# A change to a kernel

A Trainium2 kernel in raw Bass. Each change is traced through the code before it is run; then its result is given, and at the end why.

## The inputs

From the reference program:

~~~python
kernel_name = 'mk_lm_tower_d4_tok_ids256_r4_b9722d'
~~~

The reference program's inputs, by name, type and shape:

~~~text
x: int32 [4, 512]
mask_BSS_b0_1: bool [4, 512, 512]
fside_BSS_rel_dist: float32 [4, 512, 512]
L0_tok_atom_embed: float32 [100, 64]
L0_tok_neighbor_embed: float32 [100, 64]
L0_tok_w_rd: float32 [64]
L0_tok_w1: float32 [128, 64]
L0_tok_b1: float32 [64]
L0_tok_gamma: float32 [64]
L0_tok_beta: float32 [64]
L0_tok_w2: float32 [64, 64]
L0_tok_b2: float32 [64]
L0_attn_Wks: float32 [8, 64, 32]
L0_attn_Wqs: float32 [8, 64, 32]
L0_attn_Wvs: float32 [8, 64, 64]
L0_attn_Wo: float32 [8, 64, 64]
L0_ffn_gate_w: float32 [64, 16]
L0_ffn_gate_b: float32 [16]
L0_ffn_w1: float32 [16, 64, 128]
L0_ffn_b1: float32 [16, 128]
L0_ffn_w2: float32 [16, 128, 64]
L0_ffn_b2: float32 [16, 64]
L0_ffn_gamma: float32 [64]
L0_ffn_beta: float32 [64]
L1_attn_Wq: float32 [64, 64]
L1_attn_Wk: float32 [64, 64]
L1_attn_Wv: float32 [64, 64]
L1_ffn_W_gat: float32 [64, 16]
L1_ffn_att_src: float32 [4, 4]
L1_ffn_att_dst: float32 [4, 4]
L1_ffn_b_gat: float32 [16]
L1_ffn_ln_gamma: float32 [16]
L1_ffn_ln_beta: float32 [16]
L1_ffn_W1: float32 [4, 64, 128]
L1_ffn_b1: float32 [4, 128]
L1_ffn_W2: float32 [4, 128, 64]
L1_ffn_b2: float32 [4, 64]
L1_ffn_edge_index: int32 [2, 262144]
L2_attn_W_qkv: float32 [192, 64]
L2_attn_b_qkv: float32 [192]
L2_attn_kln_w: float32 [16, 1, 4]
L2_attn_kln_b: float32 [16, 1, 4]
L2_attn_vln_w: float32 [16, 1, 4]
L2_attn_vln_b: float32 [16, 1, 4]
L2_attn_W_proj: float32 [64, 64]
L2_attn_b_proj: float32 [64]
L2_ffn_router_w: float32 [8, 64]
L2_ffn_w1: float32 [8, 64, 64]
L2_ffn_b1: float32 [8, 64]
L2_ffn_w2: float32 [8, 64, 64]
L2_ffn_b2: float32 [8, 64]
L3_attn_Q: float32 [8, 32, 64]
L3_attn_K: float32 [8, 32, 64]
L3_attn_VO: float32 [8, 64, 64]
L3_ffn_ln1_w: float32 [64]
L3_ffn_ln2_w: float32 [64]
L3_ffn_wq: float32 [64, 64]
L3_ffn_wk: float32 [32, 64]
L3_ffn_wv: float32 [32, 64]
L3_ffn_wo: float32 [64, 64]
L3_ffn_router_w: float32 [8, 64]
L3_ffn_w1: float32 [8, 170, 64]
L3_ffn_w2: float32 [8, 64, 170]
L3_ffn_w3: float32 [8, 170, 64]
~~~

## The kernel

This version passes the check below. Parts that the changes do not touch are left out, as marked.

~~~python
from contextlib import ExitStack, contextmanager
import numpy as np
import concourse.bass as bass
from concourse import mybir
F32 = mybir.dt.float32
BF16 = mybir.dt.bfloat16
I32 = mybir.dt.int32
F8 = mybir.dt.float8e5
U8 = mybir.dt.uint8
U32 = mybir.dt.uint32
ALU = mybir.AluOpType
ACT = mybir.ActivationFunctionType
AX = mybir.AxisListType
P = 128
B, S, D = 4, 512, 64
NT = B * S // P
TB = S // P
N = B * S
ATOMS = 100
# ... lines 20 to 25 left out
        self.sem = ctx.enter_context(nc.semaphore(name))
# ... lines 27 to 75 left out
def _program(nc, T, out, ctx):
# ... lines 77 to 106 left out
    XT2 = sb("XT2", [P, N])
# ... lines 108 to 117 left out
    KEYS, EDGE = 2136, 6144
    late = sb("late", [P, KEYS + EDGE])
# ... lines 120 to 122 left out
    for group, a, end in ((last_weights, 0, KEYS), (late_weights, KEYS, KEYS + EDGE)):
        for n in group:
            rows, cols = T["w_" + n].shape
            W["w_" + n] = late[0:rows, a:a + cols]
# ... lines 127 to 221 left out
    arena = sb("arena", [P, 16384])
    def part(at, shape, dt=F32, rows=P):
        words = int(np.prod(shape)) * (1 if dt == U8 else 4) // 4
        v = arena[0:rows, at:at + words]
        if dt != F32:
            v = v.bitcast(dt)
        names = "abcdef"[:len(shape)]
        if len(shape) > 1:
            v = v.rearrange(f"p ({' '.join(names)}) -> p {' '.join(names)}", **{n: k for n, k in zip(names, shape)})
        return v
    identh = sb("identh", [P, P], BF16)
    causalh = sb("causalh", [P, 2, P], BF16)
    QT = part(0, [3, S])
    KT = part(1536, [3, S])
    PT = part(3072, [2, 2, 2, S])
    CT = part(7168, [2, S])
    MT = part(8192, [2, S // 2]).bitcast(BF16)
    M3 = part(8704, [2, TB, P // 2]).bitcast(BF16)
    XO = part(9216, [NT, D])
    ON = part(10240, [2, 2, TB * D])
    RS = part(11264, [2, S])
    VO = part(12288, [4, D + 1])
# ... lines 244 to 265 left out
    def softmax_attention(nh, G, batch, project, vo_src, vo_of, values, dst, scale, ones=1.0, causal=False, rope=None):
# ... lines 267 to 310 left out
        with nc.Block() as block:
            @block.tensor
            def _(eng):
# ... lines 314 to 326 left out
                def rows(s):
# ... lines 328 to 390 left out
                for s in range(TB):
                    rows(s)
                maxima(0)
                if TB < U:
                    rows(TB)
                for s in range(U + 1):
# ... lines 397 to 407 left out
                    if s + ahead < U:
                        rows(s + ahead)
# ... lines 410 to 429 left out
                    nc.scalar.copy(MT[:, g % 2, :], PSh[:, bank(("T", g, 0)), 0:S]).then_inc(max_ready.sem, 1)
# ... lines 431 to 554 left out
    AT = part(3072, [2, 2, TB, P])
    KK = part(5120, [TB - 1, P])
    SS = part(5504, [TB - 1, D])
    EE = part(5696, [2, S])
# ... lines 559 to 795 left out
    GT2 = sb("GT2", [P, N], BF16)
    HM = part(4608, [2, S])
    HA = part(0, [3, S])
    HG = part(1536, [4, S])
    OT = part(3584, [2, S])
# ... lines 801 to 809 left out
    def experts(E, T, rows, w1, w2, act_fn, gate, base, dst, b1=None, w3=None, b2=None, store=False, aside=None):
# ... lines 811 to 822 left out
        with nc.Block() as block:
# ... lines 824 to 835 left out
            def _(eng):
                def up(n):
# ... lines 838 to 843 left out
                    ins = nc.tensor.matmul(PS[0:rows, up_bank(n), :], w1(i)[r], XT2[r, b * S:(b + 1) * S], start=True, stop=True)
                    if w3:
                        ins = nc.tensor.matmul(PS[0:rows, w3_bank(n), :], w3(i)[r], XT2[r, b * S:(b + 1) * S], start=True, stop=True)
# ... lines 847 to 855 left out
                def down(n):
# ... lines 857 to 865 left out
                    nc.tensor.matmul(PS[half(i), out_bank(b), :], w2(i), HG[0:rows, n % 4, :],
# ... lines 867 to 884 left out
            def _(eng):
                for n in range(U + LAG):
                    if n < U:
# ... lines 888 to 892 left out
                            else:
                                eng.wait_ge(gated_done.sem, k0 + n - 2)
                        bias = b1(i) if b1 else 0.0
                        nc.scalar.activation(HA[0:rows, n % 3, :], PS[0:rows, up_bank(n), :], act_fn, bias=bias).then_inc(hidden_done.sem, 1)
                    if n >= 3 and n - 3 < U and tiles[n - 3][1] == T - 1:
                        b = tiles[n - 3][0]
                        eng.wait_ge(down_done.sem, d0 + (b + 1) * T)
                        if b >= 2:
                            eng.wait_ge(turned_done.sem, t0 + b - 1)
                        nc.scalar.copy(OT[:, b % 2, :], PS[:, out_bank(b), :]).then_inc(out_copied.sem, 1)
            @block.vector
            def _(eng):
                for n in range(U + LAG + 2):
                    if n < U:
                        eng.wait_ge(hidden_done.sem, h0 + n + 1)
                        if w3:
                            ha = HA[0:rows, n % 3, :]
                            if n >= 2:
                                eng.wait_ge(gated_done.sem, k0 + n - 1)
                            nc.vector.tensor_tensor(HM[0:rows, n % 2, :], ha, PS[0:rows, w3_bank(n), :], ALU.mult).then_inc(mixed_done.sem, 1)
                            eng.wait_ge(mixed_done.sem, m0 + n + 1)
                            ha = HM[0:rows, n % 2, :]
                        else:
                            ha = HA[0:rows, n % 3, :]
                        eng.wait_ge(gates_done.sem, g0 + n + 1)
                        if n >= 4:
                            eng.wait_ge(down_done.sem, d0 + n - 3)
                        nc.vector.tensor_tensor(HG[0:rows, n % 4, :], ha, PS[0:rows, gate_bank(n), :], ALU.mult).then_inc(gated_done.sem, 1)
                    if LAG + 1 <= n < U + LAG + 1 and tiles[n - LAG - 1][1] == T - 1:
                        b = tiles[n - LAG - 1][0]
                        y = slice(b * TB, (b + 1) * TB)
                        eng.wait_ge(turned_done.sem, t0 + b + 1)
                        nc.vector.tensor_tensor(dst[:, y, :], PS[:, out_bank(b), 0:TB * D].rearrange("p (t d) -> p t d", d=D), base[:, y, :], ALU.add).then_inc(out_added.sem, 1)
                eng.wait_ge(out_added.sem, a0 + B)
        for signal, k in ((up_done, U), (gates_done, U), (down_done, U), (turned_done, B), (hidden_done, U), (mixed_done, U if w3 else 0),
                          (gated_done, U), (out_copied, B), (out_added, B)):
            signal.count += k
    def bins_folded(eng):
        done = [0]
        def step(ins):
            ins.then_inc(folded.sem, 1)
            done[0] += 1
        def settled():
            eng.wait_ge(folded.sem, done[0])
        v = nc.gpsimd
        step(v.tensor_scalar(whole_counts, counted_sets[:], ROUND, None, ALU.add))
        settled()
        step(v.tensor_scalar(whole_counts, whole_counts, -ROUND, None, ALU.add))
        settled()
        step(v.tensor_tensor(fine_counts, counted_sets[:], whole_counts, ALU.subtract))
        settled()
        n = 2 * SETS
        while n:
            for x in (whole_counts, fine_counts):
                step(v.tensor_tensor(x[:, 0:n], x[:, 0:n], x[:, n:2 * n], ALU.add))
            settled()
            n //= 2
        for level, x, by in ((0, fine_counts, 1024.0), (1, whole_counts, 0.25)):
            for z in range(2):
                step(v.tensor_scalar(bins[:].rearrange("p (z b x l y) -> p z l x y b", z=2, b=4, x=2, l=2)[:, z, level],
                                     x[:, 0].rearrange("p (z x y b) -> p z x y b", z=2, x=2, y=2)[:, z], by, None, ALU.mult))
        settled()
    def features(w, srcs_T, dst, scale=None, bias=None):
        rows = dst.shape[0]
        with stage(pe=4, act=4) as (block, tallies):
            @block.tensor
            def _(eng):
                pe, _, _, _ = tallies()
                for c in range(4):
                    terms = w(c) if callable(w) else [(w, srcs_T[:, c * S:(c + 1) * S])]
                    for j, (l, r) in enumerate(terms):
                        ins = nc.tensor.matmul(PS[0:rows, c, :], l, r, start=(j == 0), stop=(j == len(terms) - 1))
                    ins.then_inc(pe.up(), 1)
            @block.scalar
            def _(eng):
                pe, act, _, _ = tallies()
                for c in range(4):
                    eng.wait_ge(tensor_done.sem, pe.at(c + 1))
                    nc.scalar.activation(dst[:, c * S:(c + 1) * S], PS[0:rows, c, :], ACT.Identity,
                                         bias=0.0 if bias is None else bias, scale=1.0 if scale is None else scale).then_inc(act.up(), 1)
# ... lines 973 to 980 stand in the diff
    R = sb("R", [P, NT, D])
    KVm = sb("KVm", [D, B, D])
    MV = sb("MV", [D, 8 * D])
    notident = sb("notident", [P, P])
    w = lambda n: W["w_" + n][:]
    row = lambda n: W["r_" + n][:]
    NF = XT
    EPP = EDGES // P
    LOWS, HIGHS = 64, 32
    CH = 128
    NCH, Q = EPP // CH, CH // 4
    GROUP = 16
    SETS = EPP // (4 * 4 * GROUP)
    WORDS = (LOWS // 2 + HIGHS) // 4
    ROUND = 1.5 * 2.0 ** 25
    GONE = -1.0e9
    edge_src = late[:, KEYS:KEYS + EPP].bitcast(I32)
    edge_dst = late[:, KEYS + EPP:KEYS + 2 * EPP].bitcast(I32)
    spell = lambda k: late[:, KEYS + WORDS * CH * k:KEYS + WORDS * CH * (k + 1)]
    words = [spell(k).bitcast(I32).rearrange("p (g n) -> p g n", g=Q) for k in range(3)]
    low_words = [x[:, :, 0:32].rearrange("p g (e z s) -> p z g e s", e=4, z=2) for x in words]
    high_words = [x[:, :, 32:64].rearrange("p g (e w) -> p g e w", e=4) for x in words]
    spelt = [spell(k).bitcast(F8).rearrange("p (g n) -> p g n", g=Q) for k in range(3)]
    key = late[:, 0:EPP]
    clamped = XT2[:].bitcast(I32)
    powers = part(10240, [3, EPP], I32)
    lows, high = powers[:, 0:2], powers[:, 2]
    alive = R[:].rearrange("p a b -> p (a b)").bitcast(BF16)
    one = sb("one", [P, 1], I32)
    COLS = EPP + 224
    drawn_keys = part(12800, [COLS])
    peak = sb("peak", [P, 8])
    hits = sb("hits", [P, NT])
    counted_sets = sb("counted_sets", [P, 2 * SETS * GROUP // 8, 32])
    whole_counts = tA[:].rearrange("p a b -> p (a b)").rearrange("p (g n) -> p g n", n=32)
    fine_counts = tB[:].rearrange("p a b -> p (a b)").rearrange("p (g n) -> p g n", n=32)
    bins = sb("bins", [P, LOWS])
    edges_in = Signal(ctx, nc, "edges_in")
    first_in = Signal(ctx, nc, "first_in")
    mask_in = Signal(ctx, nc, "mask_in")
    rel_in = [Signal(ctx, nc, "rel_in%d" % b) for b in range(B)]
    rest_in = Signal(ctx, nc, "rest_in")
    late_in = Signal(ctx, nc, "late_in")
    last_in = Signal(ctx, nc, "last_in")
    made = Signal(ctx, nc, "constants_made")
    keyed = Signal(ctx, nc, "edges_keyed")
    one_made = Signal(ctx, nc, "one_made")
    ids_hot = Signal(ctx, nc, "ids_hot")
    rel_masked = Signal(ctx, nc, "rel_masked")
    embedded = Signal(ctx, nc, "embedded")
    embed_out = Signal(ctx, nc, "embed_out")
    near_done = Signal(ctx, nc, "near_done")
    near_out = Signal(ctx, nc, "near_out")
    near_summed = Signal(ctx, nc, "near_summed")
    near_copied = Signal(ctx, nc, "near_copied")
    joint_done = Signal(ctx, nc, "joint_done")
    joint_out = Signal(ctx, nc, "joint_out")
    spread_out = Signal(ctx, nc, "spread_out")
    rooted = Signal(ctx, nc, "rooted")
    lit = Signal(ctx, nc, "lit")
    lit_turned = Signal(ctx, nc, "lit_turned")
    lit_copied = Signal(ctx, nc, "lit_copied")
    token_done = Signal(ctx, nc, "token_done")
    token_out = Signal(ctx, nc, "token_out")
    words_ready = Signal(ctx, nc, "words_ready")
    binned = Signal(ctx, nc, "binned")
    binned_out = Signal(ctx, nc, "binned_out")
    folded = Signal(ctx, nc, "bins_folded")
    drawn = Signal(ctx, nc, "drawn")
    FIRST = ["w_atom_embed", "w_neighbor_embed", "w_w_rd", "w_tok_w1a", "w_tok_w1b", "w_tok_w2", "r_tok_b1", "r_tok_gamma", "r_tok_beta", "r_tok_b2",
             "w_f0_b2", "w_f1_b2", "w_f2_b2"]
    LATE = ["w_" + n for n in late_weights]
    LAST = ["w_" + n for n in last_weights]
    REST = [n for n in W if n not in FIRST + LATE + LAST]
    held = lambda n: T[n] if n.startswith("w_") else T[n].partition_broadcast(P)
    by_batch = lambda t, b: t[:, b * TB:(b + 1) * TB]
    def opening():
        with nc.Block() as block:
            @block.sync
            def _(eng):
# ... lines 1061 to 1067 stand in the diff
                    eng.dma_start(W[n][:], held(n)).then_inc(rest_in.sem, 16)
                eng.wait_ge(rest_in.sem, 16 * len(REST))
            @block.gpsimd
            def _(eng):
                v = nc.gpsimd
                eng.wait_ge(first_in.sem, 16 * (2 + len(FIRST)))
                v.tensor_copy(identh[:], ident).then_inc(made.sem, 1)
                v.tensor_scalar(notident[:], ident, -1.0, 1.0, ALU.mult, ALU.add).then_inc(made.sem, 1)
                v.tensor_copy(pickh[:], C["pick"]).then_inc(made.sem, 1)
                v.tensor_copy(causalh[:, 0, :], C["causal"]).then_inc(made.sem, 1)
                v.tensor_scalar(causalh[:, 1, :], C["lower"], -1.0, -NEG, ALU.add, ALU.mult).then_inc(made.sem, 1)
                n_made = 5
                for n in range(3):
                    rest = W["w_f%d_b2" % n][:]
                    for k in range(3):
                        v.tensor_copy(b2h[:, n, k, :], rest).then_inc(made.sem, 1)
                        n_made += 1
                        if k < 2:
                            eng.wait_ge(made.sem, n_made)
                            v.tensor_tensor(b2rest[:, n, :], rest, b2h[:, n, k, :], ALU.subtract).then_inc(made.sem, 1)
                            n_made += 1
                            eng.wait_ge(made.sem, n_made)
                            rest = b2rest[:, n, :]
                v.memset(G3[:], 0.0).then_inc(made.sem, 1)
                eng.wait_ge(words_ready.sem, NCH)
                v.memset(drawn_keys, GONE).then_inc(made.sem, 1)
            @block.vector
            def _(eng):
                v = nc.vector
                top = float(2 ** 22)
                def keyed_step(ins, k):
                    ins.then_inc(keyed.sem, 1)
                    eng.wait_ge(keyed.sem, k)
# ... lines 1101 to 1106 stand in the diff
                                        ALU.logical_shift_left if shift >= 0 else ALU.logical_shift_right, ALU.bitwise_and)
                    for w in range(8):
                        ins = v.tensor_scalar(high_words[k % 3][..., w], high[:, at].rearrange("p (g e) -> p g e", e=4), 6 - w if w <= 6 else 1, 0x40404040,
                                              ALU.logical_shift_left if w <= 6 else ALU.logical_shift_right, ALU.bitwise_and)
                    ins.then_inc(words_ready.sem, 1)
                def mask(b):
                    eng.wait_ge(rel_in[b].sem, 16)
                    x = by_batch(REL, b)
                    v.scalar_tensor_tensor(out=x, in0=by_batch(ADJ, b), scalar=0.0, in1=x, op0=ALU.not_equal, op1=ALU.mult).then_inc(rel_masked.sem, 1)
                    eng.wait_ge(rel_masked.sem, 2 * b + 1)
                    for j in range(TB):
                        y = REL[:, b * TB + j, j * P:(j + 1) * P]
                        ins = v.tensor_tensor(y, y, notident[:], ALU.mult)
                    ins.then_inc(rel_masked.sem, 1)
                def joined(c):
                    tiles = slice(c * 8, (c + 1) * 8)
                    eng.wait_ge(joint_done.sem, c + 1)
                    v.tensor_tensor(Y[:, tiles, :], PS[:, 4 + c, :].rearrange("p (t n) -> p t n", n=D), bc(row("tok_b1"), 1, 8), ALU.add).then_inc(joint_out.sem, 1)
                def tokens(c):
                    tiles = slice(c * 8, (c + 1) * 8)
                    eng.wait_ge(token_done.sem, c + 1)
                    v.tensor_tensor(H[:, tiles, :], PS[:, 4 + c, :].rearrange("p (t n) -> p t n", n=D), bc(row("tok_b2"), 1, 8), ALU.add).then_inc(token_out.sem, 1)
                v.memset(one[:], 1).then_inc(one_made.sem, 1)
                eng.wait_ge(edges_in.sem, 32)
                keyed_step(v.tensor_scalar(clamped, edge_src, float(N - 1), None, ALU.is_ge), 1)
                keyed_step(v.scalar_tensor_tensor(out=key, in0=edge_dst, scalar=-float(N), in1=edge_src, op0=ALU.mult, op1=ALU.subtract), 2)
                keyed_step(v.scalar_tensor_tensor(out=key, in0=clamped, scalar=-16.0 * top, in1=key, op0=ALU.mult, op1=ALU.add), 3)
                eng.wait_ge(first_in.sem, 16 * (2 + len(FIRST)))
                v.tensor_scalar(OH[:], ids[:], C["col"][0:ATOMS], None, ALU.is_equal).then_inc(ids_hot.sem, 1)
                keyed_step(v.tensor_scalar(high, edge_dst, 6, None, ALU.logical_shift_right), 4)
                keyed_step(v.tensor_tensor(high, clamped, high, ALU.logical_shift_left), 5)
                eng.wait_ge(one_made.sem, 1)
# ... lines 1139 to 1145 stand in the diff
                eng.wait_ge(mask_in.sem, 16)
                eng.wait_ge(made.sem, 2)
# ... lines 1148 to 1174 stand in the diff
                v.tensor_tensor(X[:], tA[:], bc(st[:, 3, :], 2, D), ALU.mult).then_inc(spread_out.sem, 1)
                eng.wait_ge(spread_out.sem, 8)
# ... lines 1177 to 1188 stand in the diff
                def bin_chunk(k):
                    eng.wait_ge(words_ready.sem, k + 1)
                    m = k // 2
                    if k % 2 == 0 and m >= 2:
                        eng.wait_ge(binned_out.sem, 4 * (m - 1))
                    for g in range(Q):
                        n = (k % 2 * Q + g) // GROUP
                        ins = nc.tensor.matmul(PS[:, 6 + m % 2, n * P:(n + 1) * P], spelt[k % 3][:, g, P:2 * P], spelt[k % 3][:, g, 0:P],
                                               start=g % GROUP == 0, stop=g % GROUP == GROUP - 1)
                    ins.then_inc(binned.sem, 1)
                def near_sum(b, j):
                    if j == 0:
                        eng.wait_ge(near_out.sem, b // 2 + 1)
                        eng.wait_ge(rel_masked.sem, 2 * b + 2)
                        eng.wait_ge(embed_out.sem, b + 1)
                    ins = nc.tensor.matmul(PS[0:D, b, :], NB[:, b * TB + j, :], REL[:, b * TB + j, :], start=j == 0, stop=j == TB - 1)
                    if j == TB - 1:
                        ins.then_inc(near_summed.sem, 1)
                def joint(t):
                    if t % TB == 0:
                        eng.wait_ge(near_copied.sem, t // TB + 1)
                    if t % 8 == 0:
                        eng.wait_ge(near_out.sem, t // 8 + 1)
                    o = PS[:, 4 + t // 8, (t % 8) * D:(t % 8 + 1) * D]
                    nc.tensor.matmul(o, ET[:, t * P:(t + 1) * P], w("tok_w1a"), start=True, stop=False)
                    ins = nc.tensor.matmul(o, NF[:, t * P:(t + 1) * P], w("tok_w1b"), start=False, stop=True)
                    if t % 8 == 7:
                        ins.then_inc(joint_done.sem, 1)
                def turn(t):
                    if t == 0:
                        eng.wait_ge(lit.sem, 1)
                    if t % TB == 0:
                        eng.wait_ge(near_copied.sem, t // TB + 1)
                    ins = nc.tensor.transpose(PS[0:D, t // TB, (t % TB) * P:(t % TB + 1) * P], X[:, t, :], ident)
                    if t % TB == TB - 1:
                        ins.then_inc(lit_turned.sem, 1)
                def token(t):
                    if t % TB == 0:
                        eng.wait_ge(lit_copied.sem, t // TB + 1)
                    if t % 8 == 0:
                        eng.wait_ge(joint_out.sem, t // 8 + 1)
                    ins = nc.tensor.matmul(PS[:, 4 + t // 8, (t % 8) * D:(t % 8 + 1) * D], XT[:, t * P:(t + 1) * P], w("tok_w2"), start=True, stop=True)
                    if t % 8 == 7:
                        ins.then_inc(token_done.sem, 1)
                eng.wait_ge(first_in.sem, 16 * (2 + len(FIRST)))
                eng.wait_ge(ids_hot.sem, 1)
                for c in range(4):
                    nc.tensor.matmul(PS[0:D, c, :], w("atom_embed"), OH[:, c * S:(c + 1) * S], start=True, stop=True).then_inc(embedded.sem, 1)
                for t in range(NT):
                    ins = nc.tensor.matmul(PS[:, 4 + t // 8, (t % 8) * D:(t % 8 + 1) * D], OH[:, t * P:(t + 1) * P], w("neighbor_embed"), start=True, stop=True)
                    if t % 8 == 7:
                        ins.then_inc(near_done.sem, 1)
                bin_chunk(0)
                for b in range(B):
                    for j in range(TB):
                        near_sum(b, j)
                    bin_chunk(1 + b)
                for t in range(8):
                    joint(t)
# ... lines 1248 to 1271 stand in the diff
                for c in range(2):
                    eng.wait_ge(near_done.sem, c + 1)
                    nc.scalar.copy(NB[:, c * 8:(c + 1) * 8, :], PS[:, 4 + c, :].rearrange("p (t n) -> p t n", n=D)).then_inc(near_out.sem, 1)
                eng.wait_ge(keyed.sem, 5)
                def bins_out(m):
                    eng.wait_ge(binned.sem, 2 * m + 2)
                    for e in range(4):
                        own = slice(32 * e, 32 * e + 32)
                        nc.scalar.copy(counted_sets[own, 4 * m:4 * m + 4], PS[own, 6 + m % 2, :].rearrange("p (g n) -> p g n", n=P)[:, :, own]).then_inc(binned_out.sem, 1)
                for b in range(B):
                    eng.wait_ge(near_summed.sem, b + 1)
                    nc.scalar.activation(NF[:, b * S:(b + 1) * S], PS[0:D, b, :], ACT.Identity, bias=0.0, scale=w("w_rd")).then_inc(near_copied.sem, 1)
                    if b % 2 == 0:
                        bins_out(b // 2)
                bins_out(2)
                eng.wait_ge(spread_out.sem, 6)
                nc.scalar.activation(st[:, 3, :], st[:, 2, :], ACT.Sqrt).then_inc(rooted.sem, 1)
                bins_out(3)
                eng.wait_ge(spread_out.sem, 10)
                nc.scalar.activation(X[:], X[:], ACT.Silu).then_inc(lit.sem, 1)
                for c in range(4):
                    eng.wait_ge(lit_turned.sem, c + 1)
                    nc.scalar.copy(XT[:, c * S:(c + 1) * S], PS[0:D, c, :]).then_inc(lit_copied.sem, 1)
                    if c == 1:
                        bins_out(4)
                for m in range(5, SETS):
                    bins_out(m)
                eng.wait_ge(binned_out.sem, 4 * SETS)
    opening()
    picked = lambda e, n: pickh[:, e:e + 1].to_broadcast([P, n])
    one_gate = lambda e: [(slice(0, P), picked(e, P))]
    norm_steps = [Signal(ctx, nc, "norm_steps_q%d" % q) for q in range(4)]
    norm_roots = [Signal(ctx, nc, "norm_squares_and_roots_q%d" % q) for q in range(4)]
    gate_steps = [Signal(ctx, nc, "gate_steps_h%d" % h) for h in range(2)]
    gate_exps = [Signal(ctx, nc, "gate_exps_h%d" % h) for h in range(2)]
    weights_scaled = Signal(ctx, nc, "weights_scaled")
    products_done = Signal(ctx, nc, "products_done")
    products_copied = Signal(ctx, nc, "products_copied")
    tiles_turned = Signal(ctx, nc, "tiles_turned")
    turned_copied = Signal(ctx, nc, "turned_copied")
    quarter_projected = Signal(ctx, nc, "quarter_projected")
    projection_out = Signal(ctx, nc, "projection_out")
    quarter_gates = Signal(ctx, nc, "quarter_gates_turned")
    gates_copied = Signal(ctx, nc, "gates_copied")
    class Norm:
        def __init__(self, src, dst, eps=LN_EPS, center=True, gamma=None, beta=None, plus=None):
            self.src, self.dst, self.eps, self.center, self.gamma, self.beta, self.plus = src, dst, eps, center, gamma, beta, plus
            self.done = (5 if center else 3) + (gamma is not None) + (beta is not None)
            self.steps = self.done + (plus is not None)
    def entry(norms=(), turned=None, proj=(), gates=None, products=None, scales=(), late=False, aside=None):
        quarter = lambda q: slice(q * TB, (q + 1) * TB)
        first = [sum(m.steps for m in norms[:i]) for i in range(len(norms))]
        NS = sum(m.steps for m in norms)
        nv, na = [s.count for s in norm_steps], [s.count for s in norm_roots]
        gv, ga = [s.count for s in gate_steps], [s.count for s in gate_exps]
        p0, c0 = products_done.count, products_copied.count
        t0, x0, q0, o0 = tiles_turned.count, turned_copied.count, quarter_projected.count, projection_out.count
        y0, z0, w0 = quarter_gates.count, gates_copied.count, weights_scaled.count
        rows = None if turned is None else turned.shape[0]
        out = norms[-1].dst if norms else None
        ready = first[-1] + norms[-1].done if norms else 0
        when = [{}, {}]
        place = lambda j, t, n: PS[:, 4 + 2 * j + t // 8, t % 8 * proj[j][1]:(t % 8 + n) * proj[j][1]]
        with nc.Block() as block:
            if aside is not None:
                @block.gpsimd
                def _(eng):
                    aside(eng)
            if late:
                @block.sync
                def _(eng):
                    eng.wait_ge(late_in.sem, 16 * len(LATE))
            @block.vector
            def _(eng):
                v = nc.vector
                def norm(m, i, q):
                    own, tq = norm_steps[q], quarter(q)
                    base = nv[q] + first[norms.index(m)]
                    root = na[q] + 2 * norms.index(m)
                    x = m.src[:, tq]
# ... lines 1352 to 1478 left out
            def _(eng):
# ... lines 1480 to 1496 left out
                if turned is not None:
                    for q in range(4):
                        eng.wait_ge(tiles_turned.sem, t0 + q + 1)
                        nc.scalar.copy(turned[:, q * S:(q + 1) * S], PS[0:rows, q, :]).then_inc(turned_copied.sem, 1)
# ... lines 1501 to 1513 left out
            def _(eng):
                def turn(q):
                    eng.wait_ge(norm_steps[q].sem, nv[q] + ready)
                    for t in range(q * TB, (q + 1) * TB):
                        for r in range(rows // D):
# ... lines 1519 to 1561 left out
    def l0_ffn():
        entry([Norm(H, X)], turned=XT2[:], proj=[(w("f0_gate"), 16, L16, row("f0_gate_b"))], gates=(16, None), late=True)
# ... lines 1564 to 1574 left out
    srclo, srchi, dstlo, dsthi = (part(6144 + k * (COLS // 2), [COLS // 2]).bitcast(BF16) for k in range(4))
    OHs = part(0, [2, C4, P // 2]).bitcast(BF16)
    OHd = part(512, [4, C4, P])
    OHsT = part(2560, [2, C4, P // 2]).bitcast(BF16)
    OHdT = part(3072, [2, C4, P // 2]).bitcast(BF16)
    spread = part(3584, [2, C4, 16, SV])
# ... lines 1581 to 1595 left out
    trips = sb("trips", [P, 1], I32)
# ... lines 1597 to 1604 left out
    whole = sb("whole", [P, 4 * C4], I32)
    parts_i = sb("parts_i", [P, 4, 4 * C4], I32)
# ... lines 1607 to 1658 left out
    def counted(eng, n, trips, span, f, base=0):
# ... lines 1660 to 1727 left out
    def graph_zeros(eng):
        v = nc.gpsimd
        for x in (part(512, [2048]), spread.rearrange("p a c h v -> p (a c h v)"), maskS[:], maskD[:], vals[:]):
# ... lines 1731 to 2003 left out
    def l3_ffn():
# ... lines 2005 to 2013 left out
        F = 114
# ... lines 2015 to 2024 left out
def laid_out(i):
# ... lines 2026 to 2029 left out
    o["ids"] = g("x").astype(np.int32).reshape(N)
    pairs = lambda a: np.ascontiguousarray(a.reshape(B, S, TB, P).transpose(3, 0, 2, 1).reshape(P, NT, S))
    o["rel"] = pairs(g("fside_BSS_rel_dist"))
    o["adj"] = pairs(g("mask_BSS_b0_1").view(np.uint8)).view(np.int32)
# ... lines 2034 to 2076 left out
    NF, F = 12, 114
    rows = lambda a: np.pad(a.reshape(-1, D), ((0, NF * F - 8 * 170), (0, 0))).reshape(NF, F, D)
    W["f3_w1"], W["f3_w3"] = (halves(rows(g("L3_ffn_" + n)).transpose(0, 2, 1)) for n in ("w1", "w3"))
    W["f3_w2"] = ex(rows(g("L3_ffn_w2").transpose(0, 2, 1)))
# ... lines 2081 to 2092 left out
def kernel(**inputs):
# ... lines 2094 to 2097 left out
    T = {n: nc.dram_tensor("in_" + n, list(a.shape), mybir.dt.from_np(a.dtype), kind="ExternalInput").ap() for n, a in arrays.items()}
# ... lines 2099 to 2102 left out
~~~

## The check

Each version is built for the chip and then run in the instruction-level simulator with its race detector on. The run must end, and the outputs must be finite and agree with the reference within bounds. A version can fail by a data race, a semaphore race, a deadlock, NaN or inf, wrong values, a read of memory that it has not written, or a refusal by the build. The simulator fills memory that was never written with NaN and refuses most reads of bytes that still belong to an earlier tile. The race detector takes semaphore waits and drains, with what follows from them, as order. Queue order serves between TensorE's matmuls and transposes, except in the row-tile case below; on another engine it does not order a compute instruction's write after an earlier compute instruction's read, whatever the distance. It also counts as data races, when nothing orders them, two engines on one PSUM bank and 32-partition quadrant, reads included; two matmuls from different row tiles of one tiling mode into one bank and quadrant; and two Pool instructions in which different Q7 cores both read or both write the same 16 partitions, the cores being counted from each operand's start partition. A wait on an engine's compute instruction covers its earlier compute instructions. Most reads of SBUF or PSUM bytes last written under another tensor's name are refused, padding included.

## Change 1, to the kernel above

~~~diff
--- before.py
+++ after.py
@@ -973,8 +973,8 @@
     REL = part(0, [NT, S])
     ADJ = part(8192, [NT, S], U8)
     ADJ4 = part(8192, [NT, S // 4], I32)
-    OH = part(10240, [N], rows=ATOMS)
-    ids = part(12288, [N], I32, rows=ATOMS)
+    OH = late[0:ATOMS, KEYS + 4096:KEYS + 4096 + N]
+    ids = part(14336, [N], I32, rows=ATOMS)
     NB = sb("NB", [P, NT, D])
     ET = sb("ET", [D, N])
     Y = sb("Y", [P, NT, D])
@@ -1061,7 +1061,8 @@
                 eng.dma_start(edge_src, T["edges"][0]).then_inc(edges_in.sem, 16)
                 eng.dma_start(edge_dst, T["edges"][1]).then_inc(edges_in.sem, 16)
                 eng.dma_start(Cc[:], T["consts"]).then_inc(first_in.sem, 16)
-                eng.wait_ge(first_in.sem, 16 * (2 + len(FIRST)))
+                eng.wait_ge(edges_in.sem, 32)
+                eng.dma_start(ADJ4, T["adj"]).then_inc(mask_in.sem, 16)
                 for b in range(B):
                     eng.dma_start(by_batch(REL, b), by_batch(T["rel"], b)).then_inc(rel_in[b].sem, 16)
                 for n in REST:
@@ -1101,6 +1102,8 @@
                 def spell_out(k):
                     if k >= 3:
                         eng.wait_ge(binned.sem, k - 2)
+                    if k == 2:
+                        eng.wait_ge(near_done.sem, 2)
                     at = slice(k * CH, (k + 1) * CH)
                     for s, shift in enumerate((4, 3, 0, -1)):
                         v.tensor_scalar(low_words[k % 3][..., s], lows[:, :, at].rearrange("p z (g e) -> p z g e", e=4), abs(shift), 0x50505050,
@@ -1139,7 +1142,6 @@
                 eng.wait_ge(ids_hot.sem, 1)
                 keyed_step(v.tensor_scalar(lows[:, 1], edge_dst, LOWS - 1, 32, ALU.bitwise_and, ALU.bitwise_xor), 6)
                 keyed_step(v.tensor_tensor(lows[:, 1], one[:].to_broadcast([P, EPP]), lows[:, 1], ALU.logical_shift_left), 7)
-                eng.wait_ge(near_done.sem, 2)
                 keyed_step(v.tensor_scalar(lows[:, 0], edge_dst, LOWS - 1, None, ALU.bitwise_and), 8)
                 keyed_step(v.tensor_tensor(lows[:, 0], one[:].to_broadcast([P, EPP]), lows[:, 0], ALU.logical_shift_left), 9)
                 spell_out(0)
@@ -1148,27 +1150,28 @@
                 for b in range(B):
                     mask(b)
                     spell_out(1 + b)
+                spell_out(5)
                 keyed_step(v.tensor_scalar(alive, key, -top, None, ALU.is_gt), 10)
                 keyed_step(v.reduce_sum(peak[:, 4:5], alive, axis=AX.X), 11)
                 joined(0)
-                spell_out(5)
+                spell_out(6)
                 v.tensor_copy(peak[:, 5:6], peak[:, 4:5]).then_inc(keyed.sem, 1)
                 joined(1)
                 eng.wait_ge(joint_out.sem, 2)
                 v.reduce_sum(st[:, 0, :], Y[:], axis=AX.X).then_inc(spread_out.sem, 1)
                 eng.wait_ge(spread_out.sem, 1)
                 v.tensor_scalar(st[:, 1, :], st[:, 0, :], 1.0 / D, None, ALU.mult).then_inc(spread_out.sem, 1)
-                spell_out(6)
+                spell_out(7)
                 eng.wait_ge(spread_out.sem, 2)
                 v.tensor_tensor(tA[:], Y[:], bc(st[:, 1, :], 2, D), ALU.subtract).then_inc(spread_out.sem, 1)
                 eng.wait_ge(spread_out.sem, 3)
                 v.tensor_tensor(tB[:], tA[:], tA[:], ALU.mult).then_inc(spread_out.sem, 1)
-                spell_out(7)
+                spell_out(8)
                 eng.wait_ge(spread_out.sem, 4)
                 v.reduce_sum(st[:, 2, :], tB[:], axis=AX.X).then_inc(spread_out.sem, 1)
                 eng.wait_ge(spread_out.sem, 5)
                 v.tensor_scalar(st[:, 2, :], st[:, 2, :], 1.0 / D, LN_EPS, ALU.mult, ALU.add).then_inc(spread_out.sem, 1)
-                spell_out(8)
+                spell_out(9)
                 eng.wait_ge(rooted.sem, 1)
                 v.reciprocal(st[:, 3, :], st[:, 3, :]).then_inc(spread_out.sem, 1)
                 eng.wait_ge(spread_out.sem, 7)
@@ -1177,12 +1180,12 @@
                 v.tensor_tensor(X[:], X[:], bc(row("tok_gamma"), 1, NT), ALU.mult).then_inc(spread_out.sem, 1)
                 eng.wait_ge(spread_out.sem, 9)
                 v.tensor_tensor(X[:], X[:], bc(row("tok_beta"), 1, NT), ALU.add).then_inc(spread_out.sem, 1)
-                for k in range(9, 12):
+                for k in range(10, 13):
                     spell_out(k)
                 tokens(0)
-                spell_out(12)
+                spell_out(13)
                 tokens(1)
-                for k in range(13, NCH):
+                for k in range(14, NCH):
                     spell_out(k)
             @block.tensor
             def _(eng):
@@ -1248,24 +1251,23 @@
                 bin_chunk(5)
                 for t in range(8, NT):
                     joint(t)
-                for k in range(6, 9):
+                for k in range(6, 10):
                     bin_chunk(k)
                 for c in range(2):
                     for t in range(8):
                         turn(8 * c + t)
-                    bin_chunk(9 + c)
+                    bin_chunk(10 + c)
                 for c in range(2):
                     for t in range(8):
                         token(8 * c + t)
-                    bin_chunk(11 + c)
-                for k in range(13, NCH):
+                    bin_chunk(12 + c)
+                for k in range(14, NCH):
                     bin_chunk(k)
             @block.scalar
             def _(eng):
                 eng.dma_start(ids[:], T["ids"].partition_broadcast(ATOMS)).then_inc(first_in.sem, 16)
                 for n in FIRST:
                     eng.dma_start(W[n][:], held(n)).then_inc(first_in.sem, 16)
-                eng.dma_start(ADJ4, T["adj"]).then_inc(mask_in.sem, 16)
                 for c in range(4):
                     eng.wait_ge(embedded.sem, c + 1)
                     nc.scalar.copy(ET[:, c * S:(c + 1) * S], PS[0:D, c, :]).then_inc(embed_out.sem, 1)
~~~

### Trace

1. The diff, hunk by hunk.
 - Hunk 1: `OH` moves from arena 10240 to `late[0:ATOMS, KEYS+4096 : KEYS+6144]`. `ids` moves from arena 12288 to arena 14336.
 - Hunk 2: sync no longer waits on `first_in`. It waits `edges_in` 32, loads `ADJ4` with `mask_in`, then loads REL.
 - Hunk 3: `spell_out(2)` gains `wait_ge(near_done.sem, 2)`.
 - Hunk 4: the `near_done` wait before the `lows[:, 0]` steps goes away.
 - Hunk 5: `spell_out(5)` moves before keyed step 10, and each later spelling moves up by one.
 - Hunk 6: the vector tail is renumbered (10 to 12, then 13, then 14 onward).
 - Hunk 7: the `bin_chunk` order on TensorE is renumbered (6 to 9, 10+c, 12+c, 14 onward), and the scalar queue loses the ADJ4 load.

2. Sizes. `clamped = XT2[:]` is [P, 2048] and takes the result of an operation on `edge_src`, which is [P, EPP], so EPP = 2048. That agrees with EDGE = 6144 and with `part(10240, [3, EPP])` ending at 16384. Hence NCH = 16, Q = 32, SETS = 8, WORDS = 16, and `spell(k)` is 2048 words from KEYS + 2048k. In the arena, `lows[:, 0]` is 10240..12288, `lows[:, 1]` is 12288..14336 and `high` is 14336..16384.

3. New place of `OH`. It is KEYS+4096..KEYS+6144, which is exactly `spell(2)`. `edge_src` is KEYS..+2048 and `edge_dst` is +2048..+4096, so neither is touched. Does a spelling overwrite it while TensorE still reads? Chunk 2 is the first to write `spell(2)`, and `if k == 2: eng.wait_ge(near_done.sem, 2)` precedes it. The second `near_done` increment sits on the last OH matmul, and the Trainium skill's page on TensorE states that matmuls complete in program order, so the four atom_embed matmuls are covered too. TensorE itself waits `ids_hot` 1 before reading OH. This closes.

4. The removed `near_done` wait before keyed step 8 protected OH at `lows[:, 0]`. OH has left 10240..12288, so that hazard has left with it.

5. New place of `ids`: 14336..16384 on 100 partitions, which is all of `high`. The DMA writes it and `first_in` covers the DMA before the vector read. The question is who overwrites it. The vector code in order is:
 - `eng.wait_ge(first_in.sem, 16 * (2 + len(FIRST)))`
 - `v.tensor_scalar(OH[:], ids[:], C["col"][0:ATOMS], None, ALU.is_equal).then_inc(ids_hot.sem, 1)`
 - `keyed_step(v.tensor_scalar(high, edge_dst, 6, None, ALU.logical_shift_right), 4)`
 - `keyed_step(v.tensor_tensor(high, clamped, high, ALU.logical_shift_left), 5)`
 - `eng.wait_ge(one_made.sem, 1)`
 - `eng.wait_ge(ids_hot.sem, 1)`

6. Does a wait stand between the read of `ids` and the first write of `high`? `keyed_step` takes an instruction already issued, adds the increment and then waits, so the wait for `keyed` 4 comes after the write. The preceding wait for `keyed` 3 comes before the OH instruction and does not cover it. The `ids_hot` wait is two writes too late. In the old layout `ids` lay at 12288..14336, which is `lows[:, 1]`, first written by step 6 after the `ids_hot` wait; that pairing is now broken.

7. Does queue order on VectorE serve? The check says that on engines other than TensorE it does not order a compute instruction's write after an earlier compute instruction's read, whatever the distance. The two instructions are direct neighbours, on partitions 0..99 and the same 2048 words. Nothing orders them, so this is a race on every schedule.

8. Sync queue. REL takes 0..8192 and ADJ4 takes 8192..10240. Neither meets `ids`, `high` or `lows`. `mask_in` reaches 16 from the one moved load, and the vector waits for 16. The vector, tensor and gpsimd queues keep their own `first_in` waits. No trouble is visible.

9. Deadlock check of the new numbering.
 - First trips: `spell_out(3)` needs `binned` 1, from `bin_chunk(0)`. `spell_out(4)` needs 2, from `bin_chunk(1)` after near_sum(0).
 - `spell_out(5)` needs 3, from `bin_chunk(2)` after batch 1. All four masks are issued before it, so near_sum is not held back.
 - Middle: `spell_out(9)` needs `binned` 7, from chunk 6, whose gate is `binned_out` 8 (bins_out 0 and 1). Chunk 8 needs `binned_out` 12, from bins_out(2), which needs `binned` 6. Chunk 9 then has words 10. Sqrt precedes bins_out(3), which needs `binned` 8.
 - `spell_out(12)` needs `binned` 10, which chunk 9 gives before any `turn`. Chunk 10 needs `binned_out` 16 from bins_out(3), which is issued before Silu.
 - Chunk 12 needs `binned_out` 20 from bins_out(4), gated on `lit_turned` 2 and `binned` 10; both come earlier. `spell_out(13)` follows `tokens(0)` and needs `binned` 11, from chunk 11 before the tokens.
 - Last: chunk 15 needs words 16, and `spell_out(15)` needs `binned` 13. Chunk 14 needs `binned_out` 24 from bins_out(5), with `binned` 12. Everything advances.

10. Ring reuse by `spell_out(5)`: it overwrites `spell(2)` after `binned` 3, which covers the reads of chunk 2. This is in order. The gpsimd `memset(drawn_keys)` over 12800..15072 still waits `words_ready` 16, after the last reads of `high` and `lows`.

11. Weighing. The ring move, the DMA move and the new order of chunks hold. The one fault is the unordered pair on `ids` and `high`, a write after a read on VectorE in the opening block. It is independent of timing and is met before any value could be compared. The forecast is a data race report.

Verdict before the run: it fails with a data race (chance of passing: 4 in 100).

### Result

The version failed with a data race.

~~~text
RaceCondition: Single-core race (core 0)
WRITE(arena) without proper synchronization with prior op READ(arena) which is DVE instruction #5, but this WRITE is only synchronized with DVE instructions through #4.
Prior Instruction I-139 : DVE TensorScalarPtr wait:S[first_in]>=240 out=[dt.float32@late_set+6232:[[8280, 100], [1, 2048]]] in=[dt.int32@arena_set+14336:[[16384, 100], [1, 2048]], dt.float32@Cc_set+657:[[1796, 100], [1, 1]]] op0=AluOpType.is_equal reverse0=False op1=AluOpType.bypass reverse1=False apply_transpose=False is_tensor_scalar_addr=False is_scalar_tensor_tensor=False is_tensor_tensor_scan=False negate_second_output=False  update:S[ids_hot]++1
Current Instruction I-140 : DVE TensorScalarPtr out=[dt.int32@arena_set+14336:[[16384, 128], [1, 2048]]] in=[dt.int32@late_set+4184:[[8280, 128], [1, 2048]], 6] op0=AluOpType.logical_shift_right reverse0=False op1=AluOpType.bypass reverse1=False apply_transpose=False is_tensor_scalar_addr=False is_scalar_tensor_tensor=False is_tensor_tensor_scan=False negate_second_output=False  update:S[edges_keyed]++1
~~~

## Trying a fix

Step 6 found this fault. I-139, DVE instruction #5, reads `ids` at `arena_set+14336`; I-140 overwrites it as `high`, synchronized only through #4. The `ids_hot` wait must precede keyed step 4, which keeps the new layout.

~~~diff
--- before.py
+++ after.py
@@ -1137,8 +1137,8 @@
                 eng.wait_ge(first_in.sem, 16 * (2 + len(FIRST)))
                 v.tensor_scalar(OH[:], ids[:], C["col"][0:ATOMS], None, ALU.is_equal).then_inc(ids_hot.sem, 1)
+                eng.wait_ge(ids_hot.sem, 1)
                 keyed_step(v.tensor_scalar(high, edge_dst, 6, None, ALU.logical_shift_right), 4)
                 keyed_step(v.tensor_tensor(high, clamped, high, ALU.logical_shift_left), 5)
                 eng.wait_ge(one_made.sem, 1)
-                eng.wait_ge(ids_hot.sem, 1)
                 keyed_step(v.tensor_scalar(lows[:, 1], edge_dst, LOWS - 1, 32, ALU.bitwise_and, ALU.bitwise_xor), 6)
                 keyed_step(v.tensor_tensor(lows[:, 1], one[:].to_broadcast([P, EPP]), lows[:, 1], ALU.logical_shift_left), 7)
~~~

The wait for `ids_hot` 1 now stands between the read of `ids` and the first write of `high`, and still precedes every later step. Its increment comes from the instruction just before it, which needs only `first_in`, so no cycle arises and no count changes. The remaining risk is a second fault that the first one hid, in the moved `OH`, the earlier loads or the renumbered chunks; the printed waits appear to cover these. Chance of passing: 92 in 100.

The patched version passed the check.

The pass confirms that waiting for `ids_hot` 1 before the first write of `high` orders the reported pair, and the check found no second fault; the patched version was not run on a chip. It cures the fault: one wait moves up and none is added. All of the change stays, though no hunk was tested alone.

## Why change 1 failed

The rule comes from the check: queue order on an engine other than TensorE does not order a compute instruction's write after an earlier compute instruction's read. Before the change `ids` lay at 12288, under `lows[:, 1]`, whose first write follows the `ids_hot` wait.

The Trainium skill's page on TensorE describes the VectorE queue as strict FIFO, and its page on VectorE measures stale data for a same-engine read after write. The fault here is a write after a read, and the failing version was not run on a chip.

The trace in hindsight. Steps 5 to 7 decided it, and they hold: `ids` shares its words with `high`, and the `ids_hot` wait comes two writes too late.

Step 9 is false in one place: "needs `binned` 11, from chunk 11". `spell_out(13)` waits for `binned` 13 - 2 = 11, and chunks 0 to 10 give 11 increments, so chunk 10 supplies it. The conclusion stands, since chunk 10 also comes before the tokens.

The patched version keeps `OH` in `spell(2)`, the `near_done` wait in `spell_out(2)`, the moved `ADJ4` load and the new chunk order. Its pass therefore bears out the conclusions of steps 3, 4, 8, 9 and 10, as far as the check goes.

To carry over. When a buffer is moved onto words that another buffer uses, find the first write to the new words and check that a wait or a drain orders it after the last read of the moved buffer, even between neighbouring VectorE instructions. A wait for a later compute instruction of the reading engine also covers that read, and between TensorE's matmuls and transposes queue order serves, except for two matmuls from different row tiles of one tiling mode into one bank and quadrant. A wait placed for the old overlap can come too late for the new one.
